# A change to a kernel

A Trainium2 kernel in raw Bass. Each change is traced through the code before it is run; then its result is given, and at the end why.

## The inputs

The reference program's inputs, by name, type and shape:

~~~text
L0_attn_Z_in: float32 [4, 256, 256]
L0_attn_A_l: float32 [32, 32]
L0_attn_r_l: float32 [1]
L0_attn_B_l: float32 [32, 32]
L0_attn_C_l: float32 [32, 32]
L0_ffn_rn_pre1: float32 [256]
L0_ffn_rn_pre2: float32 [256]
L0_ffn_rn_post1: float32 [256]
L0_ffn_rn_post2: float32 [256]
L0_ffn_rn_post: float32 [256]
L0_ffn_w_gate: float32 [256, 1024]
L0_ffn_w_up: float32 [256, 1024]
L0_ffn_w_down: float32 [1024, 256]
L0_ffn_router_w: float32 [256, 8]
L0_ffn_router_scale: float32 [256]
L0_ffn_per_expert_scale: float32 [8]
L0_ffn_we_gate: float32 [8, 256, 128]
L0_ffn_we_up: float32 [8, 256, 128]
L0_ffn_we_down: float32 [8, 128, 256]
L1_attn_w_dkv: float32 [128, 256]
L1_attn_w_q: float32 [256, 256]
L1_attn_w_uk: float32 [256, 128]
L1_attn_w_uv: float32 [256, 128]
L1_attn_w_o: float32 [256, 256]
L1_ffn_wg: float32 [256, 8]
L1_ffn_w1: float32 [8, 128, 256]
L1_ffn_w2: float32 [8, 256, 128]
~~~

## The kernel

This version passes the check below. Parts that the changes do not touch are left out, as marked.

~~~python
from collections import namedtuple
from contextlib import ExitStack
import concourse.bass as bass
from concourse import mybir
F32 = mybir.dt.float32
F32R = mybir.dt.float32r
U32 = mybir.dt.uint32
ALU = mybir.AluOpType
ACT = mybir.ActivationFunctionType
AX = mybir.AxisListType
P = 128
D = 256
TOKENS = 1024
TILES = TOKENS // P
BT = 4
BLK = BT * P
KC = D // P
E = 8
J0 = 8
U0 = J0 + E
U1 = E
LN_EPS = 1e-5
RMS_EPS = 1e-6
ROOT = float(D) ** -0.5
SA = 32
HEADS = 16
HD = D // HEADS
SLOT = 32
SEQ = 256
LAG = 2
STAGES = ["ffn0", "attn0", "ffn0", "ffn1", "attn1", "ffn1"]
WA = 2 * D + 2 * P + D + D + 2 * D
W_Q, W_C, W_K, W_V, W_O = 0, 2 * D, 3 * D, 4 * D, 5 * D
ROWS = 3 * HD
STEP = 64
Stage = namedtuple("Stage", "s kind p k before after d0 d1")
FAR = 3.0e38
NA = 3
N_SETUP = 6
def program(nc, x_in, w0, w1, wr, pre, posts, att0, r0, ident_in, cap_in, iota_in, wa, sel_in, bias_in, out,
            stages=STAGES):
    with ExitStack() as ctx:
        def sb(name, shape, dt=F32):
            return ctx.enter_context(nc.sbuf_tensor(name, shape, dt))
        def sem(name):
            return ctx.enter_context(nc.semaphore(name))
        ps = ctx.enter_context(nc.psum_tensor("ps", [P, 8, 512], F32))
# ... lines 48 to 53 left out
        NST = 2
# ... lines 55 to 104 left out
        with ExitStack() as first:
            def sb0(name, shape, dt=F32R):
                return first.enter_context(nc.sbuf_tensor(name, shape, dt))
# ... lines 108 to 207 left out
        v_ps = sem("v_in_psum")
        v_s = sem("v_ready")
        st_ps = sem("stack_in_psum")
        sta_s = sem("stack_by_act")
        std_s = sem("stack_by_dve")
        s_ps = sem("scores_in_psum")
        sm_s = sem("scores_biased")
# ... lines 215 to 241 left out
        def zt_count(p):
            return sum(1 for st in plan if st.kind != "attn0" for b in range(2) if st.p + b <= p)
        def units(st, b, kind):
            return {"ffn0": U0, "ffn1": U1}[kind] * ({"ffn0": st.d0, "ffn1": st.d1}[kind] + b * (st.kind == kind))
        def before(st, b):
            return st.kind if b else st.before
        blocks_before_attn1 = [st.d1 for st in plan if st.kind == "attn1"][0] if "attn1" in stages else 0
        def prepare_at(st, b):
            return 5 if b == 0 else 4
        last_ffn0 = max(st.s for st in plan if st.kind == "ffn0")
        WL = 4
        TK = 11
        by_act = (1, 3)
        def copied(hd):
            mine = [j for j in range(4) if (j in by_act) == (hd % 4 in by_act)]
            return pta_s if hd % 4 in by_act else ptd_s, len(mine) * (hd // 4) + mine.index(hd % 4) + 1
        def pv_bank(g):
            return 2 if g % 8 == 7 else 5
        def turn_bank(hd):
            return (3, 4, 6)[hd % 3]
        def out_bank(n, t):
            return 5 if t and n % 2 else 7
        @block.sync
        def _(sp):
            def load_x(b):
                sp.dma_start(x[:, BT * b:BT * (b + 1), :],
                             x_in[BLK * b:BLK * (b + 1), :].rearrange("(t p) d -> p t d", p=P)).then_inc(x_in_s[b], 16)
# ... lines 269 to 310 left out
            def rms(i, squares, ready, fb, mul, add):
                pool.wait_ge(squares, fb + 1)
                nc.gpsimd.tensor_scalar(ssq_e[:, i, :], ssq[:, i, :], mul, add, ALU.mult, ALU.add).then_inc(rms_e_s, 1)
                state["rms"] += 1
                pool.wait_ge(rms_e_s, state["rms"])
                nc.gpsimd.tensor_tensor(rinv[:, i, :], ssq_e[:, i, :], half[:, :], ALU.pow).then_inc(ready, 1)
            def split_squares(fb, count):
                for k, st in enumerate(st for st in plan if st.kind == "attn0"):
                    if fb == st.d0 - 1:
                        pool.wait_ge(vsq_s, 2 * k + count)
            def moe_rms(fb):
                split_squares(fb, 1)
                rms(1, msq_s, rm_s, fb, 1.0 / D, RMS_EPS)
            def sum_rms(fb):
                split_squares(fb, 2)
                rms(2, csq_s, rc_s, fb, 4.0 / D, 4.0 * RMS_EPS)
# ... lines 327 to 351 left out
            for st in plan:
                for b in range(2):
                    if st.kind == "ffn1":
                        hidden_lo(st, b)
                    else:
                        ln_scale(st.p + b + 1)
                    if st.kind == "ffn0":
                        rms(0, dsq_s, rd_s, st.k + b, 1.0 / D, RMS_EPS)
                    if st.kind == "ffn0" and not (b and st.after == "ffn1"):
                        moe_rms(st.k + b)
                        sum_rms(st.k + b)
                if st.kind == "ffn1" and st.k == 0 and "attn1" in stages:
                    pool.wait_ge(wal_s, WL)
                    nc.gpsimd.memset(va[:, :, :, :], 0.0).then_inc(wal_s, 1)
                    pool.wait_ge(wal_s, WL + 1)
                    nc.gpsimd.memset(va[:, :, :, HD:HD + 1], 1.0).then_inc(wal_s, 1)
        @block.tensor
        def _(pe):
            def split3(o, lh, ll, rh, rl, start, stop, **kw):
                pe.matmul(o, lh, rh, start=start, stop=False, **kw)
                pe.matmul(o, ll, rh, start=False, stop=False, **kw)
                return pe.matmul(o, lh, rl, start=False, stop=stop, **kw)
            def transposes(p):
                pe.wait_ge(z_s, p + 1)
                if p == 0:
                    pe.wait_ge(ident_s, 16)
                for kc in range(KC):
                    for t in range(BT):
                        mm = pe.transpose(ps[:, kc, t * P:(t + 1) * P], z2[:, p % 2, t, kc * P:(kc + 1) * P],
                                          ident[:, :])
                mm.then_inc(zt_s, 1)
            def logits_t(which, bank, first):
                if first:
                    pe.wait_ge(wr_split, 1)
                for kc in range(KC):
                    mm = split3(ps[:, bank, :], wr_h[:, which, kc, :], wr_l[:, which, kc, :],
                                zh[:, kc, :], zl[:, kc, :], kc == 0, kc == KC - 1)
                mm.then_inc(lgt_ps_s, 1)
            def logits(bank, n):
                pe.wait_ge(lgt_s, n + 1)
                for t in range(BT):
                    mm = pe.transpose(ps[:, bank, t * E:(t + 1) * E], lgt[:, t * P:(t + 1) * P], ident[0:E, 0:E])
                mm.then_inc(lg_ps_s, 1)
            def left_downs(st, b):
                if before(st, b) == "ffn0":
                    for i in (LAG, 1):
                        down0(units(st, b, "ffn0") - i)
                if before(st, b) == "ffn1":
                    for i in (LAG, 1):
                        down1(units(st, b, "ffn1") - i)
            def block_start(st, b):
                if before(st, b) == "ffn0":
                    pe.wait_ge(prod_s, units(st, b, "ffn0") - 1)
                if before(st, b) == "ffn1":
                    pe.wait_ge(ah1_s, units(st, b, "ffn1"))
                if before(st, b) != "attn1":
                    transposes(st.p + b)
                left_downs(st, b)
            def split_ready(p):
                pe.wait_ge(zh_s, zt_count(p))
                pe.wait_ge(zl_s, zt_count(p))
            def ffn0(st):
                k = st.k
                for b in range(2):
                    for c in range(U0):
                        n, fb = U0 * (k + b) + c, k + b
                        if c == 0:
                            if before(st, b) != "attn0":
                                block_start(st, b)
                            split_ready(st.p + b)
                        if fb == 0:
                            pe.wait_ge(w_hi, c + 1)
                            pe.wait_ge(w_lo, c + 1)
                        if n >= 2:
                            pe.wait_ge(prod_s, n - 1)
                        for g in range(2):
                            for kc in range(KC):
                                mm = split3(ps[:, 2 * (n % 2) + g, :], w0u_h[:, c, kc, g, :], w0u_l[:, c, kc, g, :],
                                            zh[:, kc, :], zl[:, kc, :], kc == 0, kc == KC - 1)
                        mm.then_inc(gu_s, 1)
                        if c == 1:
                            if before(st, b) == "attn0":
                                for i in range(2):
                                    pe.wait_ge(x_s[i], st.s)
                            elif fb:
                                pe.wait_ge(acc_s, E * fb - 1)
                            logits_t(0, 6, fb == 0)
                        if c == 3:
                            logits(6, routed["ffn0", fb])
                        if c >= LAG:
                            down0(n - LAG)
            def down0(n):
                fb, c = divmod(n, U0)
                pe.wait_ge(ah_s, n + 1)
                pe.wait_ge(al_s, n + 1)
                if c == 0 and fb:
                    pe.wait_ge(acc_s, E * fb)
                if c == J0 and fb == 0 and "attn0" in stages:
                    pe.wait_ge(a0_set, 3)
                if c == J0:
                    pe.wait_ge(tk, TK * routed["ffn0", fb] + 1)
                if c == J0 + 1:
                    pe.wait_ge(dn_s, fb + 1)
                if c >= J0 + 2:
                    pe.wait_ge(acc_s, E * fb + c - J0 - 1)
                base = 4 if c < J0 or (c - J0) % 2 else 6
                for t in range(BT):
                    o = ps[:, base + t // 2, (t % 2) * D:(t % 2 + 1) * D]
                    start = (c == 0 and t % 2 == 0) if c < J0 else True
                    mm = split3(o, ah[:, n % NA, t * P:(t + 1) * P], al[:, n % NA, t * P:(t + 1) * P],
                                w0d_h[:, c, :], w0d_l[:, c, :], start, c >= J0 - 1, skip_group_check=c < J0)
                mm.then_inc(down_s, 1)
            def ffn1(st):
                k = st.k
                for b in range(2):
                    for c in range(U1):
                        n, fb = U1 * (k + b) + c, k + b
                        last_out = before(st, b) == "attn1"
                        if c == 0:
                            block_start(st, b)
                            if last_out:
                                out_back(3, 0)
                                out_back(3, 1)
                            split_ready(st.p + b)
                            if before(st, b) == "ffn0":
                                pe.wait_ge(prod_s, U0 * f0)
                            if fb:
                                pe.wait_ge(tk, TK * routed["ffn1", fb - 1] + 1)
                            logits_t(1, 3, not f0)
                            if last_out:
                                out_turn(3, 0)
                                out_turn(3, 1)
                        if c == 1 and last_out:
                            out_project(3, 0)
                            out_project(3, 1)
                        if fb == 0:
                            pe.wait_ge(w_hi, U0 + c + 1)
                            pe.wait_ge(w_lo, U0 + c + 1)
                        if n >= 3:
                            pe.wait_ge(ah1_s, n - 2)
                        for kc in range(KC):
                            mm = split3(ps[:, n % 3, :], w1_h[:, c, kc * P:(kc + 1) * P], w1_l[:, c, kc * P:(kc + 1) * P],
                                        zh[:, kc, :], zl[:, kc, :], kc == 0, kc == KC - 1)
                        mm.then_inc(h1_s, 1)
                        if c == 1:
                            logits(3, routed["ffn1", fb])
                        if c >= LAG:
                            down1(n - LAG)
            def down1(n):
                c, slot = n % U1, (U0 * f0 + n) % NA
                pe.wait_ge(al1_s, n + 1)
                if f0 or n >= 2:
                    pe.wait_ge(acc_s, E * f0 + n - 1)
                if "attn1" in stages and n == U1 * 2:
                    pe.wait_ge(yt_s, 8)
                for t in range(BT):
                    mm = split3(ps[:, 6 - 2 * (n % 2) + t // 2, (t % 2) * D:(t % 2 + 1) * D],
                                ah[:, slot, t * P:(t + 1) * P], al[:, slot, t * P:(t + 1) * P],
                                w1_h[:, c, D:], w1_l[:, c, D:], True, True)
                mm.then_inc(down1_s, 1)
            def attn1(st):
                p = st.p
                for b in range(2):
                    block_start(st, b)
                    if b:
                        out_back(1, 0)
                        out_back(1, 1)
                    pe.wait_ge(wal_s, WL)
                    pe.wait_ge(sel_s, 1)
                    split_ready(p + b)
                    for m in range(2):
                        for kc in range(KC):
                            w = W_Q + kc * D + m * P
                            mm = split3(ps[:, 2 + m, :], wa_h[:, w:w + P], wa_l[:, w:w + P], zh[:, kc, :], zl[:, kc, :],
                                        kc == 0, kc == KC - 1)
                        mm.then_inc(q_ps, 1)
                        if b:
                            for t in range(2):
                                (out_project if m else out_turn)(1, t)
                    for kc in range(KC):
                        w = W_C + kc * P
                        mm = split3(ps[:, 0, :], wa_h[:, w:w + P], wa_l[:, w:w + P], zh[:, kc, :], zl[:, kc, :],
                                    kc == 0, kc == KC - 1)
                    mm.then_inc(c_ps, 1)
                    for s in range(4):
                        stack(b, s)
                    pe.wait_ge(ch_s, b + 1)
                    pe.wait_ge(cl_s, b + 1)
                    if b:
                        pe.wait_ge(yt_s, 4)
                    for m in range(2):
                        w = W_K + m * P
                        split3(ps[:, 5 + m, :], wa_h[:, w:w + P], wa_l[:, w:w + P], ch[:, :], cl[:, :], True, True)\
                            .then_inc(k_ps, 1)
                    for t in range(BT):
                        mm = split3(ps[:, 7 * (1 - t // 2), (t % 2) * D:(t % 2 + 1) * D], ch[:, t * P:(t + 1) * P],
                                    cl[:, t * P:(t + 1) * P], wa_h[:, W_V:W_V + D], wa_l[:, W_V:W_V + D], True, True)
                    mm.then_inc(v_ps, 1)
                    for s in range(4, HEADS):
                        stack(b, s)
                    pe.wait_ge(sta_s, 8 * (b + 1))
                    pe.wait_ge(std_s, 8 * (b + 1))
                    pe.wait_ge(v_s, b + 1)
                    for hb in range(2 * HEADS):
                        hd = 2 * HEADS * b + hb
                        scores(hd)
                        if hb >= 3:
                            probs_turn(hd - 3)
                        if hb % 4 in (1, 2) and hb >= 8:
                            pv(hd // 4 - 2, hb % 4 - 1)
                        for i, (at, step) in enumerate(zip((7, 9, 12, 14), 2 * (out_back, out_turn, out_project))):
                            if hb == HEADS + at:
                                step(2 * b, i // 3)
                    probs_turn(2 * HEADS * (b + 1) - 3)
                    out_turn(2 * b, 1)
                    probs_turn(2 * HEADS * (b + 1) - 2)
                    for c in range(2):
                        pv(8 * (b + 1) - 2, c)
                    probs_turn(2 * HEADS * (b + 1) - 1)
                    if b == 0 or st.after:
                        transposes(p + b + 1)
                    out_project(2 * b, 1)
                    for c in range(2):
                        pv(8 * (b + 1) - 1, c)
                if st.after != "ffn1":
                    for step in (out_back, out_turn, out_project):
                        step(3, 0)
                        step(3, 1)
            def stack(b, s):
                half, i = divmod(s, HEADS // 2)
                m, pair = divmod(i, 4)
                if half == 0:
                    pe.wait_ge(qh_s, 2 * b + m + 1)
                    pe.wait_ge(ql_s, 2 * b + m + 1)
                else:
                    pe.wait_ge(kh_s, 2 * b + m + 1)
                    pe.wait_ge(kl_s, 2 * b + m + 1)
                if s == 2:
                    pe.wait_ge(ql_s, 2 * b + 2)
                if s == 3 and b == 0:
                    pe.wait_ge(acc_s, E * f0 + U1 * blocks_before_attn1)
                if s >= 4:
                    done = (HEADS * b + s - 4) // 2 + 1
                    pe.wait_ge(std_s if s % 2 else sta_s, done)
                hi, lo = (qh, ql) if half == 0 else (kh, kl)
                pe.matmul(ps[:, 1 + s % 4, :], sel[:, 2 * half, pair, :], hi[:, m, :], start=True, stop=False)
                pe.matmul(ps[:, 1 + s % 4, :], sel[:, 2 * half + 1, pair, :], lo[:, m, :], start=False, stop=True)\
                  .then_inc(st_ps, 1)
            def scores(hd):
                t0, h = (hd // HEADS % 2) * SEQ, hd % HEADS
                r0, r1 = STEP * (h % 2), STEP * (h % 2) + ROWS
                if hd >= 3:
                    pe.wait_ge(exp_s, hd - 2)
                pe.matmul(ps[:, hd % 3, 0:P], qs[r0:r1, h // 2, t0:t0 + P], ks[r0:r1, h // 2, t0:t0 + P],
                          start=True, stop=True)
                pe.matmul(ps[:, hd % 3, P:3 * P], qs[r0:r1, h // 2, t0 + P:t0 + 2 * P],
                          ks[r0:r1, h // 2, t0:t0 + 2 * P], start=True, stop=True).then_inc(s_ps, 1)
            def probs_turn(hd):
                pe.wait_ge(exp_s, hd + 1)
                if hd >= 3:
                    pe.wait_ge(*copied(hd - 3))
                for c in range(3):
                    mm = pe.transpose(ps[:, turn_bank(hd), c * P:(c + 1) * P], pb[:, hd % 4, c * P:(c + 1) * P],
                                      ident[:, :])
                mm.then_inc(t_ps, 1)
            def pv(g, c):
                n, gi = divmod(g, 4)
                if c == 0:
                    for j in (2, 3):
                        pe.wait_ge(*copied(4 * g + j))
                    if g and pv_bank(g) == 5:
                        pe.wait_ge(ot_s, g)
                for j in range(4):
                    o = ps[SLOT * j:SLOT * (j + 1), pv_bank(g), g % 2 * SEQ + c * P:(g % 2 + 1) * SEQ]
                    mm = pe.matmul(o, va[:, 2 * (n % 2) + c, 4 * gi + j, :],
                                   pbt[:, g % 2, j, c * SEQ:SEQ + c * P], start=c == 0, stop=c == 1,
                                   skip_group_check=True, tile_position=(0, SLOT * j))
                if c == 1:
                    mm.then_inc(pv_ps, 1)
            def out_back(n, t):
                pe.wait_ge(ot_s, 4 * (n + 1))
                if n:
                    pe.wait_ge(yt_s, 2 * n + t * (1 - n % 2))
                elif t:
                    pe.wait_ge(yt_s, 1)
                else:
                    pe.wait_ge(v_s, 1)
                for g in range(4):
                    mm = pe.transpose(ps[:, out_bank(n, t), g * P:(g + 1) * P], ot[n % 2][:, g, t * P:(t + 1) * P],
                                      ident[:, :])
                mm.then_inc(ob_ps, 1)
            def out_turn(n, t):
                pe.wait_ge(on_s, 2 * n + t + 1)
                for kc in range(KC):
                    mm = pe.transpose(ps[:, out_bank(n, t), kc * P:(kc + 1) * P], on[:, t, kc * P:(kc + 1) * P],
                                      ident[:, :])
                mm.then_inc(o2_ps, 1)
            def out_project(n, t):
                pe.wait_ge(oth_s, 2 * n + t + 1)
                pe.wait_ge(otl_s, 2 * n + t + 1)
                for kc in range(KC):
                    w = W_O + kc * D
                    mm = split3(ps[:, out_bank(n, t), 0:D], oth[:, t, kc, :], otl[:, t, kc, :],
                                wa_h[:, w:w + D], wa_l[:, w:w + D], kc == 0, kc == KC - 1)
                mm.then_inc(y_ps, 1)
            def attn0(st):
                p, k = st.p, st.k
                left_downs(st, 0)
                pe.wait_ge(prod_s, U0 * st.d0)
                for b in range(2):
                    z = z2[:, (p + b) % 2, :, :]
                    pe.wait_ge(z_s, p + b + 1)
                    pe.wait_ge(a0_set, 3)
                    if b:
                        pe.wait_ge(mt_s, k + 2)
                        pe.wait_ge(px_s, k + 2)
                    for i in range(2):
                        for c in range(2):
                            for t in range(2):
                                pe.matmul(ps[:, i, c * D + t * P:c * D + (t + 1) * P],
                                          z[:, 2 * i + t, c * P:(c + 1) * P], m0[:, t, :], start=True, stop=True)
                        pe.matmul(ps[0:SA, 2 + i, 0:D], pt[:, :], z[0:SA, 2 * i, :], start=True, stop=True)\
                          .then_inc(mt_ps_s, 1)
                    if b:
                        pe.wait_ge(att_s, k + 2)
                    else:
                        pe.wait_ge(acc_s, E * st.d0)
                    for i in range(2):
                        pe.wait_ge(px_s, k + 2 * b + i + 1)
                        for c in range(2):
                            mm = pe.matmul(ps[:, 4 + i, c * D:(c + 1) * D], z[0:SA, 2 * i, c * P:(c + 1) * P],
                                           pxs[:, i, :], start=True, stop=True)
                        mm.then_inc(sc_ps_s, 1)
                    if b:
                        pe.wait_ge(x_s[0], st.s + 1)
                        if st.after:
                            pe.wait_ge(mt_s, k + 4)
                            transposes(p + 2)
                    for i in range(2):
                        pe.wait_ge(mt_s, k + 2 * b + i + 1)
                        pe.wait_ge(attz_s, k + 2 * b + i + 1)
                        for dt in range(2):
                            for c in range(2):
                                mm = pe.matmul(ps[:, 6 + i, dt * D:(dt + 1) * D], mt[:, i, c, dt * P:(dt + 1) * P],
                                               att[:, i, c, :], start=c == 0, stop=c == 1)
                        mm.then_inc(o0_s, 1)
            if "attn0" in stages:
                pe.wait_ge(const_s, 16 * N_SETUP)
                pe.matmul(ps[0:SA, 7, 0:SA], a0[:, 2 * SA:3 * SA], a0[:, SA:2 * SA], start=True, stop=True)\
                  .then_inc(pt_ps_s, 1)
            for st in plan:
                {"ffn0": ffn0, "ffn1": ffn1, "attn0": attn0, "attn1": attn1}[st.kind](st)
            last = st._replace(before=st.kind, d0=f0, d1=blocks["ffn1"])
            left_downs(last, 0)
        @block.scalar
        def _(act):
            def weights_hi(u):
                act.wait_ge(stage_s[u % NST], 16 * (u // NST + 1))
                raw = stage[:, u % NST, :]
                if u < U0:
                    if u == 0:
                        act.wait_ge(pre_s, 16)
                    for kc in range(KC):
                        nc.scalar.activation(w0u_h[:, u, kc, :, :], raw[:, kc * D:(kc + 1) * D], ACT.Copy,
                                             scale=pre_c[:, int(u >= J0), kc:kc + 1])
                    nc.scalar.activation(w0d_h[:, u, :], raw[:, 2 * D:3 * D], ACT.Copy).then_inc(w_hi, 1)
                else:
                    nc.scalar.activation(w1_h[:, u - U0, :], raw[:, 0:2 * D], ACT.Copy).then_inc(w_hi, 1)
            def z_hi(p):
                act.wait_ge(zt_s, zt_count(p))
                for kc in range(KC):
                    a = nc.scalar.activation(zh[:, kc, :], ps[:, kc, :], ACT.Copy)
                a.then_inc(zh_s, 1)
            def squares(i, src, wait, before, done, tiles=BT):
                act.wait_ge(*wait)
                if before[1]:
                    act.wait_ge(*before)
                for t in range(tiles):
                    a = nc.scalar.activation(sq[:, t, :], src(t), ACT.Square, accum_out=ssq[:, i, t:t + 1])
                a.then_inc(done, 1)
            def logits_t_out(n, bank):
                act.wait_ge(lgt_ps_s, n + 1)
                nc.scalar.activation(lgt, ps[0:E, bank, :], ACT.Copy).then_inc(lgt_s, 1)
            def exps(n):
                act.wait_ge(lsh_s, n + 1)
                nc.scalar.activation(lex[:, :, :], lsh[:, :, :], ACT.Exp).then_inc(lex_s, 1)
            def gelu(n):
                act.wait_ge(gu_s, n + 1)
                if n >= 2:
                    act.wait_ge(prod_s, n - 1)
                nc.scalar.activation(gel[:, n % 2, :], ps[:, 2 * (n % 2), :], ACT.Gelu_apprx_tanh).then_inc(gelu_s, 1)
            def act_hi(n):
                act.wait_ge(prod_s, n + 1)
                if n >= NA:
                    act.wait_ge(down_s, n - NA + 1)
                nc.scalar.activation(ah[:, n % NA, :], act32[:, n % 2, :], ACT.Copy).then_inc(ah_s, 1)
            def moe_squares(fb, tiles=BT):
                squares(1, lambda t: macc[:, t, :], (acc_s, E * (fb + 1)), (dsq_s, fb + 1), msq_s, tiles)
            def sum_squares(fb, tiles=BT):
                squares(2, lambda t: comb[:, t, :], (comb_s, fb + 1), (msq_s, fb + 1), csq_s, tiles)
            def left_hi(st, b):
                if before(st, b) == "ffn0":
                    act_hi(units(st, b, "ffn0") - 1)
            def ffn0(st):
                p, k = st.p, st.k
                for b in range(2):
                    for c in range(U0):
# ... lines 759 to 786 left out
            def ffn1(st):
                p, k = st.p, st.k
                for b in range(2):
                    for c in range(U1):
# ... lines 791 to 802 left out
                        if n >= 2:
                            act.wait_ge(al1_s, n - 1)
                        elif n == 0 and f0:
                            act.wait_ge(al_s, U0 * f0)
                        if c == 0 and before(st, b) == "attn1":
# ... lines 808 to 823 left out
            def attn1(st):
                p = st.p
                for b in range(2):
# ... lines 827 to 840 left out
                    for s in range(0, HEADS, 2):
                        act.wait_ge(st_ps, HEADS * b + s + 1)
                        dst = (qs if s < HEADS // 2 else ks)[:, s % (HEADS // 2), :]
                        nc.scalar.activation(dst, ps[:, 1 + s % 4, :], ACT.Copy).then_inc(sta_s, 1)
                    for hb in range(2 * HEADS):
                        hd = 2 * HEADS * b + hb
                        if hb >= 4 and hd % 4 in by_act:
                            probs_t(hd - 4)
                        if hb == HEADS + 10:
                            out_hi(2 * b, 0)
                        act.wait_ge(sm_s, hd + 1)
# ... lines 852 to 855 left out
                        nc.scalar.activation(pb[:, hd % 4, P:3 * P], ps[:, hd % 3, P:3 * P], ACT.Exp,
                                             bias=nmin[:, hd % 4, 1:2], scale=-1.0).then_inc(exp_s, 1)
                        if hb % 4 == 2 and hb >= 8:
                            out_t(hd // 4 - 2)
                    for i in (4, 3, 2, 1):
# ... lines 861 to 870 left out
            def probs_t(hd):
                act.wait_ge(t_ps, hd + 1)
                if hd >= 8:
                    act.wait_ge(pv_ps, hd // 4 - 1)
                nc.scalar.activation(pbt[:, hd // 4 % 2, hd % 4, :], ps[:, turn_bank(hd), 0:3 * P], ACT.Copy)\
                  .then_inc(pta_s, 1)
            def out_t(g):
                act.wait_ge(pv_ps, g + 1)
                if g >= 8:
                    act.wait_ge(ob_ps, 2 * (g // 4 - 1))
                nc.scalar.activation(ot[g // 4 % 2][:, g % 4, :], ps[:, pv_bank(g), g % 2 * SEQ:(g % 2 + 1) * SEQ], ACT.Copy).then_inc(ot_s, 1)
            def out_hi(n, t):
                act.wait_ge(o2_ps, 2 * n + t + 1)
                nc.scalar.activation(oth[:, t, :, :].rearrange("p c q -> p (c q)"), ps[:, out_bank(n, t), 0:D], ACT.Copy)\
                  .then_inc(oth_s, 1)
            def attn0(st):
# ... lines 887 to 889 left out
                for b in range(2):
                    for i in range(2):
                        n = k + 2 * b + i
                        act.wait_ge(mt_ps_s, n + 1)
                        if b:
                            act.wait_ge(o0_s, n - 1)
                        elif i == 0:
                            act.wait_ge(prod_s, U0 * st.d0)
                        nc.scalar.activation(mt[:, i, :, :], ps[:, i, :], ACT.Copy).then_inc(mt_s, 1)
# ... lines 899 to 921 left out
        def _(dve):
            steps = {"tk": 0}
            step = sem("setup_dve")
            V = nc.vector
# ... lines 926 to 939 left out
            def router_weights():
                dve.wait_ge(const_s, 16 * N_SETUP)
                dve.wait_ge(pre_s, 16)
                dve.wait_ge(setup_pool, 3)
                for kc in range(KC):
                    V.tensor_scalar(wr_raw[:, 0, kc, :], wr_raw[:, 0, kc, :], pre_c[:, 2, kc:kc + 1], ROOT,
                                    ALU.mult, ALU.mult).then_inc(step, 1)
                dve.wait_ge(step, KC)
                V.tensor_copy(wr_h[:, :, :, 0:E], wr_raw[:, :, :, :]).then_inc(step, 1)
                dve.wait_ge(step, 1 + KC)
                V.tensor_tensor(wr_l[:, :, :, 0:E], wr_raw[:, :, :, :], wr_h[:, :, :, 0:E].bitcast(F32),
                                ALU.subtract).then_inc(wr_split, 1)
# ... lines 952 to 980 left out
            def z_lo(p):
                dve.wait_ge(zh_s, zt_count(p))
                for kc in range(KC):
                    i = V.tensor_tensor(zl[:, kc, :], ps[:, kc, :], zh[:, kc, :].bitcast(F32), ALU.subtract)
                i.then_inc(zl_s, 1)
            def tstep(i):
                i.then_inc(tk, 1)
                steps["tk"] += 1
            def tdone():
                dve.wait_ge(tk, steps["tk"])
# ... lines 991 to 1049 left out
            def acc0(n):
                fb, c = divmod(n, U0)
                if c < J0:
                    return
                e = c - J0
                if e == 0 and fb:
                    dve.wait_ge(mn_s, fb)
                accumulate(macc, down_s, n + 1, E * fb + e, e, 6 if e % 2 == 0 else 4, fb % 2,
                           TK * (routed["ffn0", fb] + 1))
            def product(n):
                dve.wait_ge(gelu_s, n + 1)
                if n >= 2:
                    dve.wait_ge(ah_s, n - 1)
                    dve.wait_ge(al_s, n - 1)
                V.tensor_tensor(act32[:, n % 2, :], gel[:, n % 2, :], ps[:, 2 * (n % 2) + 1, :], ALU.mult)\
                 .then_inc(prod_s, 1)
            def act_lo(n):
                dve.wait_ge(ah_s, n + 1)
                if n >= NA:
                    dve.wait_ge(down_s, n - NA + 1)
                V.tensor_tensor(al[:, n % NA, :], act32[:, n % 2, :], ah[:, n % NA, :].bitcast(F32), ALU.subtract)\
                 .then_inc(al_s, 1)
            def dense_norm(fb):
                dve.wait_ge(rd_s, fb + 1)
                if fb:
                    dve.wait_ge(fin_s, fb)
                for t in range(BT):
                    i = V.scalar_tensor_tensor(comb[:, t, :], ps[:, 4 + t // 2, (t % 2) * D:(t % 2 + 1) * D],
                                               rinv[:, 0, t:t + 1], post_b[:, 0:D], ALU.mult, ALU.mult)
                i.then_inc(dn_s, 1)
            def moe_norm(fb):
                dve.wait_ge(rm_s, fb + 1)
                dve.wait_ge(dn_s, fb + 1)
                if fb:
                    dve.wait_ge(x_s[(fb - 1) % 2], x_count(fb - 1))
                for t in range(BT):
                    i = V.scalar_tensor_tensor(tmp[:, t, :], macc[:, t, :], rinv[:, 1, t:t + 1],
                                               post_b[:, D:2 * D], ALU.mult, ALU.mult)
                i.then_inc(mn_s, 1)
                if fb < f0 - 1 or plan[-1].kind == "ffn0":
                    dve.wait_ge(mn_s, fb + 1)
                    V.tensor_tensor(comb[:, :, :], comb[:, :, :], tmp[:, :, :], ALU.add).then_inc(comb_s, 1)
            def finish0(fb, b):
                dve.wait_ge(rc_s, fb + 1)
                dve.wait_ge(comb_s, fb + 1)
                for t in range(BT):
                    i = V.scalar_tensor_tensor(tmp[:, t, :], comb[:, t, :], rinv[:, 2, t:t + 1],
                                               post_b[:, 2 * D:3 * D], ALU.mult, ALU.mult)
                i.then_inc(fin_s, 1)
                dve.wait_ge(fin_s, fb + 1)
                xb = x[:, BT * b:BT * (b + 1), :]
                V.tensor_tensor(xb, xb, tmp[:, :, :], ALU.add).then_inc(x_s[b], 1)
            def x_count(fb):
                return [st.s for st in plan if st.kind == "ffn0" and st.k == fb // 2 * 2][0] + 1
            def left_lo(st, b):
                left_acc(st, b, 3)
                if before(st, b) == "ffn0":
                    act_lo(units(st, b, "ffn0") - 1)
            def left_acc(st, b, i, later=False):
                if before(st, b) == "ffn0":
                    acc0(units(st, b, "ffn0") - i)
                if before(st, b) == "ffn1":
                    acc1(units(st, b, "ffn1") - i, later)
            def prepare(p, part):
                if p < norms:
                    (normalise if part else ln_stats)(p)
# ... lines 1116 to 1195 left out
            def stage_of(fb):
                return [st.s for st in plan if st.kind == "ffn1" and st.k == fb // 2 * 2][0]
            def acc1(n, later=False):
                fb, e = divmod(n, U1)
                b = fb % 2
                if e == 0 and fb:
                    dve.wait_ge(x_s[1 - b], stage_of(fb - 1) + 1)
                elif e == 0 and f0:
                    dve.wait_ge(prod_s, U0 * f0)
                if e == 0 and fb == 2 and "attn1" in stages:
                    dve.wait_ge(ob_ps, 6)
                accumulate(macc1, down1_s, n + 1, E * f0 + n, e, 6 - 2 * (n % 2), b, TK * (routed["ffn1", fb] + 1))
                if e == E - 1 and not later:
                    finish1(fb)
            def finish1(fb):
                b = fb % 2
                dve.wait_ge(acc_s, E * f0 + U1 * (fb + 1))
                xb = x[:, BT * b:BT * (b + 1), :]
                V.scalar_tensor_tensor(xb, macc1[:, :, :], 0.5, xb, ALU.mult, ALU.add).then_inc(x_s[b], 1)
            def attn1(st):
                p = st.p
                for b in range(2):
# ... lines 1218 to 1246 left out
                    for t in range(BT):
                        v = ps[:, 7 * (1 - t // 2), (t % 2) * D:(t % 2 + 1) * D].rearrange("p (h d) -> p h d", d=HD)
                        i = V.tensor_copy(va[:, t, :, 0:HD], v)
                    i.then_inc(v_s, 1)
                    for s in range(5, HEADS, 2):
                        stack_out(b, s)
                    for hb in range(2 * HEADS):
                        hd = 2 * HEADS * b + hb
                        if hb in (HEADS + 8, HEADS + 15):
                            out_norm(2 * b, hb // (HEADS + 15))
                        if hb == HEADS + 11:
                            out_lo(2 * b, 0)
                        if hb == HEADS + 13:
                            out_add(p, 2 * b, 0)
                        bias_min(hd)
                        if hb >= 4 and hd % 4 not in by_act:
                            probs_t(hd - 4)
                        if hb == 6 or hb == 10:
                            prepare(p + b + 1, hb // 8)
                    for i in (4, 3, 2, 1):
                        if (4 - i) not in by_act:
# ... lines 1268 to 1277 left out
            def stack_out(b, s):
                dve.wait_ge(st_ps, HEADS * b + s + 1)
                V.tensor_copy((qs if s < HEADS // 2 else ks)[:, s % (HEADS // 2), :], ps[:, 1 + s % 4, :])\
                 .then_inc(std_s, 1)
            def bias_min(hd):
                dve.wait_ge(s_ps, hd + 1)
                if hd >= 4:
                    dve.wait_ge(exp_s, hd - 3)
                if hd == 0:
                    dve.wait_ge(sel_in_s, 32)
                for c, (lo, hi) in enumerate(((0, P), (P, 3 * P))):
                    s = ps[:, hd % 3, lo:hi]
                    i = V.tensor_tensor_reduce(s, s, bias[:, lo:hi], 1.0, FAR, ALU.add, ALU.min,
                                               nmin[:, hd % 4, c:c + 1])
                i.then_inc(sm_s, 1)
            def probs_t(hd):
                dve.wait_ge(t_ps, hd + 1)
                if hd >= 8:
                    dve.wait_ge(pv_ps, hd // 4 - 1)
                V.tensor_copy(pbt[:, hd // 4 % 2, hd % 4, :], ps[:, turn_bank(hd), 0:3 * P]).then_inc(ptd_s, 1)
            def out_norm(n, t):
                c = 2 * n + t + 1
                dve.wait_ge(ob_ps, c)
                if c > 2:
                    dve.wait_ge(o2_ps, c - 2)
                o = ps[:, out_bank(n, t), :].rearrange("p (h s) -> p h s", s=SLOT)
                V.reciprocal(rec[:, t, :], o[:, :, HD]).then_inc(rec_s, 1)
                dve.wait_ge(rec_s, c)
                V.tensor_tensor(on[:, t, :].rearrange("p (h d) -> p h d", d=HD), o[:, :, 0:HD],
                                rec[:, t, :].rearrange("p (h o) -> p h o", o=1).broadcast_to([P, HEADS, HD]),
                                ALU.mult).then_inc(on_s, 1)
            def out_lo(n, t):
                dve.wait_ge(oth_s, 2 * n + t + 1)
                V.tensor_tensor(otl[:, t, :, :].rearrange("p c q -> p (c q)"), ps[:, out_bank(n, t), 0:D],
                                oth[:, t, :, :].rearrange("p c q -> p (c q)").bitcast(F32), ALU.subtract)\
                 .then_inc(otl_s, 1)
            def out_add(p, n, t):
                c = 2 * n + t + 1
                dve.wait_ge(y_ps, c)
                xt = x[:, 2 * n + t, :]
                V.tensor_tensor(xt, xt, ps[:, out_bank(n, t), 0:D], ALU.add).then_inc(yt_s, 1)
                if t == 1 and n % 2:
                    dve.wait_ge(yt_s, c)
                    V.memset(mark[:, :], 0.0).then_inc(x_s[n // 2], 1)
            def last_squares(i, src, wait):
                dve.wait_ge(*wait)
                if i == 1:
                    dve.wait_ge(dsq_s, wait[1] // E)
                else:
                    dve.wait_ge(msq_s, wait[1])
                for t in (2, 3):
                    s = V.tensor_tensor_reduce(sq[:, t, :], src[:, t, :], src[:, t, :], 1.0, 0.0, ALU.mult, ALU.add,
                                               ssq[:, i, t:t + 1])
                s.then_inc(vsq_s, 1)
            def attn0_setup():
                dve.wait_ge(const_s, 16 * N_SETUP)
                for t in range(2):
                    i = V.tensor_scalar(m0[:, t, :], ident[:, :], r0c[:, 0:1], None, ALU.mult)
                i.then_inc(a0_set, 1)
                dve.wait_ge(a0_set, 1)
                V.tensor_copy(m0[0:SA, 0, 0:SA], a0[:, 0:SA]).then_inc(a0_set, 1)
                dve.wait_ge(pt_ps_s, 1)
                V.tensor_copy(pt[:, :], ps[0:SA, 7, 0:SA]).then_inc(a0_set, 1)
            def attn0(st):
# ... lines 1342 to 1346 left out
                for b in range(2):
# ... lines 1348 to 1366 left out
                    if b == 0:
                        finish0(st.d0 - 1, 1)
                        prepare(p + 1, 0)
                        prepare(p + 1, 1)
                    elif st.after:
                        z_lo(p + 2)
                    for i in range(2):
# ... lines 1374 to 1389 left out
def kernel(**inputs):
# ... lines 1391 to 1422 left out
    arrays = {
        "x": a["L0_attn_Z_in"].reshape(TOKENS, D), "w0": w0, "w1": w1, "wr": wr, "pre": pre, "posts": posts,
        "att0": att0, "r0": a["L0_attn_r_l"], "ident": np.eye(P, dtype=np.float32), "cap": cap,
        "iota": np.tile(np.arange(E, dtype=np.float32), BT), "wa": wa, "sel": sel, "bias": bias,
# ... lines 1427 to 1429 left out
    args = [nc.dram_tensor(f"in_{k}_dram", v.shape, mybir.dt.from_np(v.dtype), kind="ExternalInput").ap()
            for k, v in arrays.items()]
    out = nc.dram_tensor("out_dram", (TOKENS, D), F32, kind="ExternalOutput").ap()
# ... lines 1433 to 1436 left out
~~~

## The check

Each version is built for the chip and then run in the instruction-level simulator with its race detector on. The run must end, and the outputs must be finite and agree with the reference within bounds. A version can fail by a data race, a semaphore race, a deadlock, NaN or inf, wrong values, a read of memory that it has not written, or a refusal by the build. The simulator fills memory that was never written with NaN and refuses most reads of bytes that still belong to an earlier tile.

## Change 1, to the kernel above

~~~diff
--- before.py
+++ after.py
@@ -549,12 +549,20 @@
                     mm.then_inc(v_ps, 1)
                     for s in range(4, HEADS):
                         stack(b, s)
-                    pe.wait_ge(sta_s, 8 * (b + 1))
-                    pe.wait_ge(std_s, 8 * (b + 1))
-                    pe.wait_ge(v_s, b + 1)
                     for hb in range(2 * HEADS):
                         hd = 2 * HEADS * b + hb
+                        if hb < HEADS:
+                            s = HEADS // 2 + hb // 2
+                            pe.wait_ge(std_s if s % 2 else sta_s, 8 * b + s // 2 + 1)
+                        if hb < 3 and hd % 3 == 0:
+                            pe.wait_ge(v_s, b + 1)
+                        elif hb < 3:
+                            pe.wait_ge((sta_s, std_s)[hd % 3 - 1], 8 * b + 7)
                         scores(hd)
+                        if hb == 2:
+                            pe.wait_ge(sta_s, 8 * (b + 1))
+                            pe.wait_ge(std_s, 8 * (b + 1))
+                            pe.wait_ge(v_s, b + 1)
                         if hb >= 3:
                             probs_turn(hd - 3)
                         if hb % 4 in (1, 2) and hb >= 8:
~~~

### Trace

1. The diff has one hunk, in the tensor-queue `attn1`.
- Three waits before the head loop go: `sta_s` and `std_s` at 8(b+1), and `v_s` at b+1.
- For hb < 16 a wait for `s = 8 + hb//2` is added, on `std_s` or `sta_s` at `8*b + s//2 + 1`. It concerns `qs` and `ks`.
- For hb < 3 a wait chosen by `hd % 3` is added: `v_s`, or `sta_s`/`std_s` at 8b+7. It concerns PSUM banks 0, 1 and 2.
- The three removed waits come back after `scores(hd)` at hb == 2. No operand, shape or buffer is new.

2. Who fills the score operands? `scores` reads `qs[r0:r1, h // 2, ...]` and `ks[r0:r1, h // 2, ...]`. The scalar queue runs `for s in range(0, HEADS, 2)` and writes `(qs if s < HEADS // 2 else ks)[:, s % (HEADS // 2), :]`, adding one to `sta_s` each time. `stack_out` does the odd s and adds to `std_s`; its printed loop tail is `range(5, HEADS, 2)`, and the calls for 1 and 3 lie in left-out lines of `attn1`. `stack` itself needs `std_s` at `(HEADS * b + s - 4) // 2 + 1`, which for s = 5, b = 0 is 1 (the copy of s = 1), so the odd copies count in order.

3. Counts for b = 0:
- hb = 0, 1: s = 8, even, `sta_s` >= 5. Copies 0, 2, 4, 6, 8 give 5, so `ks` slot 0 is in. Its `qs` slot 0 is s = 0, same queue and earlier.
- hb = 2, 3: s = 9, odd, `std_s` >= 5. Copies 1, 3, 5, 7, 9 give 5; `qs` slot 1 is s = 1, earlier on the same queue.
- hb = 15: s = 15, `std_s` >= 8, already met at hb == 2.

For b = 1, hb = 0 asks `sta_s` >= 13, which is eight from the first block plus five. The copy for q is s = h//2 and the copy for k is s = 8 + h//2, of equal parity, so one semaphore does cover both. From hb = 3 on, both full counts have been waited for, hb >= 16 included. The operands are complete before every read, over all 512 columns, since each copy moves a full bank.

4. Which banks do the three early scores overwrite? `scores` writes `ps[:, hd % 3, ...]`. Earlier users in this block:
- V projection: `ps[:, 7 * (1 - t // 2), ...]` gives bank 7 for t = 0, 1 and bank 0 for t = 2, 3.
- Stack: `ps[:, 1 + s % 4, :]`. Bank 1 is last used by s = 12, bank 2 by s = 13, bank 3 by s = 14, bank 4 by s = 15.

Bank 0 is read by the vector copies into `va`, and `v_s` is raised by the last one (t = 3). Bank 1 is read by the scalar copy of s = 12, the seventh `sta_s` step. Bank 2 is read by the vector copy of s = 13, the seventh `std_s` step.

5. Does the selector match in both blocks, given that 32 is not a multiple of 3?
- b = 0: hd = 0 waits `v_s` >= 1 for bank 0; hd = 1 takes index 0, `sta_s` >= 7, for bank 1; hd = 2 takes index 1, `std_s` >= 7, for bank 2.
- b = 1: hd = 32 has 32 % 3 = 2, `std_s` >= 15, bank 2; hd = 33 is 0, `v_s` >= 2, bank 0; hd = 34 is 1, `sta_s` >= 15, bank 1.

Each bank gets the wait of its own last reader. The choice follows `hd`, not `hb`, and that settles the second block.

6. Older readers of those banks. Bank 0 also held the C projection; `ch_s` and `cl_s` at b+1 are waited for before the K projection. Banks 0 and 1 held transposed z, and `split_ready` covers both splits. Bank 2 held q (m = 0); `stack` waits for `qh_s` and `ql_s`. In b = 1, bank 2 earlier held `pv_bank(7)`; `out_back(1, 0)` waits `ot_s` >= 8 before q is projected. The last scores of b = 0 are covered in b = 1 by the still present `exp_s` wait: hd = 32 needs 30, whose last is hd = 29, bank 2.

7. Can banks 3, 4, 6, 7 or `va` be touched before their readers finish? `probs_turn(hd - 3)` first runs at hb = 3 in banks 3, 4, 6, and `pv` at hb >= 8. Both follow the hb == 2 waits, so the copies of s = 14 (bank 3) and s = 15 (bank 4) are done, and `va` is written. K in bank 6 is protected through `kh_s` and `kl_s`, waited on in `stack` for s >= 12 at the value 2b+2. These uses come no earlier relative to the moved waits.

8. Can the vector or scalar queue collide with early scores? `bias_min` updates bank hd % 3 in place after `s_ps` >= hd + 1. For hd = 1 it writes bank 1, which the scalar engine read for s = 12; the order runs copy, `sta_s`, tensor wait, scores, `s_ps`. The scalar `Exp` follows `sm_s`. While scores go into bank 0, a late scalar copy may read bank 1 or 3: different banks, no collision by the Trainium skill's page on PSUM. That page also warns of different row tiles writing one bank at once: scores use rows 0-47 or 64-111, but each of the first three targets was already evacuated, and the next writer of a bank waits for `exp_s`.

9. Is there a cycle? At hb == 2 the tensor queue waits for copies s = 14 and 15 and for V. These need `st_ps` and `v_ps`, all issued before the head loop. The vector queue finishes `va` and its stack copies before `bias_min`, and the scalar queue its copies before the exps, so neither needs anything later from the tensor queue. Scores 0 to 2 wait for exps only in b = 1, of block 0 heads (at most 32), all demanded earlier. No circle forms.

10. Semaphores: `sta_s` has one incrementing queue, so has `std_s`, and `v_s` too. Thresholds are monotone within the queue (5, 7, 8, or 13, 15, 16), with repeats harmless. ScalarE and VectorE queues are strict FIFO by the skill's TensorE page, so each value names one copy.

11. Weighing: no fault was found. The riskiest new access is the score of hd = 32 into bank 2, closed by `pe.wait_ge((sta_s, std_s)[hd % 3 - 1], 8 * b + 7)`, which gives `std_s` >= 15. The left-out parts of `attn1` are unchanged and their counts agree with `stack`. The forecast is that the version passes.

Verdict before the run: it passes the check (chance of passing: 95 in 100).

### Result

The version passed the check.

## Why change 1 passed

A near version failed with a data race:

~~~text
PsumBankConflict: PSUM bank conflict (core 0): DVE READ(ps) and the earlier PE WRITE(ps) both use PSUM bank 2, partitions 0-31, and nothing orders them: the earlier instruction is PE instruction #2403 and engine DVE is only synchronized with PE instructions through #2397.
Prior Instruction I-3400 :  PE Matmult out=[dt.float32@ps_set+1152:[[4096, 128], [1, 256]]] in=[dt.float32r@ks_set:[[4096, 48], [1, 256]], dt.float32r@qs_set+128:[[4096, 48], [1, 128]]] start_tensor_calc=True stop_tensor_calc=True tile_size=(64, 128) tile_position=(0, 0)  update:S[scores_in_psum]++1
[cut]
~~~

From that version to this one:

~~~diff
--- before.py
+++ after.py
@@ -552,7 +552,11 @@
                     for hb in range(2 * HEADS):
                         hd = 2 * HEADS * b + hb
-                        for s in (HEADS // 2 + hb // 2, HEADS - 5 + hb if hb in (1, 2) else 0):
-                            if hb < HEADS:
-                                pe.wait_ge(std_s if s % 2 else sta_s, 8 * b + s // 2 + 1)
+                        if hb < HEADS:
+                            s = HEADS // 2 + hb // 2
+                            pe.wait_ge(std_s if s % 2 else sta_s, 8 * b + s // 2 + 1)
+                        if hb < 3 and hd % 3 == 0:
+                            pe.wait_ge(v_s, b + 1)
+                        elif hb < 3:
+                            pe.wait_ge((sta_s, std_s)[hd % 3 - 1], 8 * b + 7)
                         scores(hd)
                         if hb == 2:
~~~

The first three scores reuse banks 0, 1 and 2 while earlier contents may still be being read. Bank 1's last reader is the scalar copy of s = 12. Bank 2's is the vector copy of s = 13.

`scores` picks its bank with `hd % 3`, and a block has 32 heads, so the second block starts with hd = 32 in bank 2. There `(sta_s, std_s)[hd % 3 - 1]` at `8 * b + 7` gives `std_s` >= 15, the copy of s = 13.

The near version chose the extra wait by `hb`. At hb = 0 it took `else 0`, so hd = 32 had only `sta_s` >= 13 and >= 9, with nothing for s = 13. Its message fits: offset 1152 is bank 2, column 128, and `ks_set` with `qs_set+128` is head 0 of a block's first sequence, so hd = 32. The DVE read is likely the copy of s = 13, since the message does not name it; the copy of s = 9 is already waited for in `stack`.

The `ks`/`qs` operands are covered by the s = 8 + hb//2 waits. The deciding rule, that cross-engine accesses to one bank and quadrant must be ordered, comes from the message and the Trainium skill's PSUM page.

On a chip. No chip run of this version is shown, and a pass in the simulator leaves that open.

The trace in hindsight. The forecast was right. Step 5 decided it: it ran both blocks with `hd % 3` and found `std_s` >= 15 before hd = 32 writes bank 2, exactly the order missing in the near version.

Step 10 is false in "Thresholds are monotone within the queue (5, 7, 8, or 13, 15, 16)". After 8 at hb == 2, hb = 4 waits `sta_s` >= 6 and hb = 6 `std_s` >= 6. In block 1, `std_s` is asked for 15 at hb = 0 and 13 at hb = 2. Lower waits are already met, so the conclusion stands.

The vector copies of s = 1 and 3 rested on left-out lines, as step 2 said. The pass settles, for the simulator, that these counts fit and that no cycle forms.

To carry over. When a blanket wait before a loop is split into waits per PSUM bank, choose each wait with the same index that chooses the bank, and run the second block by hand when the trip count (32) is not a multiple of the bank rotation (3).
